# A change to a kernel

A Trainium2 kernel in Tile. Each change is traced through the code before it is run; then its result is given, and at the end why.

## The inputs

From the reference program:

~~~python
kernel_name = 'mk_gnn_ffn_d4_gnn_r16_cf23c2'
~~~

The reference program's inputs, by name, type and shape:

~~~text
x: float32 [625, 512]
src: int32 [10000]
dst: int32 [10000]
edge_weight: float32 [10000]
L0_gnn_W: float32 [512, 512]
L0_gnn_b: float32 [512]
L0_ffn_ln1_g: float32 [512]
L0_ffn_ln1_b: float32 [512]
L0_ffn_Wq: float32 [512, 512]
L0_ffn_bq: float32 [512]
L0_ffn_Wk: float32 [512, 512]
L0_ffn_bk: float32 [512]
L0_ffn_Wv: float32 [512, 512]
L0_ffn_bv: float32 [512]
L0_ffn_Wo: float32 [512, 512]
L0_ffn_bo: float32 [512]
L0_ffn_gate_W: float32 [512, 8]
L0_ffn_gate_b: float32 [8]
L0_ffn_W1: float32 [8, 512, 2048]
L0_ffn_b1: float32 [8, 2048]
L0_ffn_W2: float32 [8, 2048, 512]
L0_ffn_b2: float32 [8, 512]
L1_gnn_W: float32 [512, 512]
L1_gnn_b: float32 [512]
L1_ffn_ln_g: float32 [512]
L1_ffn_ln_b: float32 [512]
L1_ffn_wg_group: float32 [512, 4]
L1_ffn_wg_inner: float32 [4, 512, 8]
L1_ffn_W1: float32 [4, 8, 512, 128]
L1_ffn_b1: float32 [4, 8, 128]
L1_ffn_W2: float32 [4, 8, 128, 512]
L1_ffn_b2: float32 [4, 8, 512]
L1_ffn_gln_g: float32 [4, 512]
L1_ffn_gln_b: float32 [4, 512]
L2_gnn_gate_W: float32 [512, 4]
L2_gnn_gate_b: float32 [4]
L2_gnn_Wl: float32 [4, 2, 512, 512]
L2_gnn_bl: float32 [4, 2, 512]
L2_gnn_Wr: float32 [4, 2, 512, 512]
L2_ffn_W_ih: float32 [4, 2048, 512]
L2_ffn_W_hh: float32 [4, 2048, 512]
L2_ffn_b_ih: float32 [4, 2048]
L2_ffn_b_hh: float32 [4, 2048]
L2_ffn_W_sel: float32 [4, 1536]
L2_ffn_b_sel: float32 [4]
L3_gnn_W1: float32 [512, 1024]
L3_gnn_b1: float32 [1024]
L3_gnn_W2: float32 [1024, 512]
L3_gnn_b2: float32 [512]
L3_ffn_pos_w: float32 [512, 1, 3]
L3_ffn_pos_b: float32 [512]
L3_ffn_qkv_w: float32 [1536, 512]
L3_ffn_qkv_b: float32 [1536]
L3_ffn_wo_w: float32 [512, 512]
L3_ffn_wo_b: float32 [512]
~~~

## The kernel

This version passes the check below. Parts that the changes do not touch are left out, as marked.

~~~python
from contextlib import ExitStack
import concourse.bass as bass
import concourse.tile as tile
from concourse import mybir
from concourse.bass import ds
from concourse._compat import with_exitstack
F32 = mybir.dt.float32
I32 = mybir.dt.int32
U32 = mybir.dt.uint32
AF = mybir.ActivationFunctionType
ALU = mybir.AluOpType
AX = mybir.AxisListType
ET = mybir.EngineType
PSUM = bass.MemoryType.PSUM
DRAM = bass.MemoryType.DRAM
N, D, P, NT = 625, 512, 125, 5
KC = D // 128
HALVES = ((0, 313), (313, 312))
EDGES = 10000
EC = EDGES // P
EPS = 1e-5
NEG = -3.0e38
FAR = -1.0e30
HEADS = 8
STEPS = 25
BLOCKS = N // STEPS
class Ctx:
    def __init__(self, tc, ins, out, stack):
        self.tc, self.nc, self.ins, self.out = tc, tc.nc, ins, out
        nc = tc.nc
        pool = lambda name, bufs, **k: stack.enter_context(tc.tile_pool(name=name, bufs=bufs, **k))
# ... lines 32 to 34 left out
        self.dram = pool("scratch", 1, space=DRAM)
        self.iota = self.keep.tile([128, N], F32, name="iota")
        nc.gpsimd.iota(self.iota, pattern=[[1, N]], base=0, channel_multiplier=0,
                       allow_small_or_imprecise_dtypes=True)
        part = self.keep.tile([128, 1], F32, name="part")
        nc.gpsimd.iota(part, pattern=[[0, 1]], base=0, channel_multiplier=1,
                       allow_small_or_imprecise_dtypes=True)
        self.ident = self.keep.tile([128, 128], F32, name="ident")
        nc.vector.tensor_scalar(self.ident, self.iota[:, :128], part, None, op0=ALU.is_equal)
        self.ones = self.keep.tile([128, 128], F32, name="ones")
        nc.vector.memset(self.ones, 1.0)
        self.x = self.keep.tile([P, NT, D], F32, name="x")
        nc.sync.dma_start(self.x, ins["x"].rearrange("(t p) d -> p t d", p=P))
        self.graph = {
            k: self.dram.tile([P, NT, N], F32, name=f"graph_{k}") for k in ("weighted", "mean", "sym")
        }
    def weight(self, src, a):
        t = self.weights.tile([128, 2048], F32, name="w")
        v = t.rearrange("p (a b) -> p a b", a=a)
        self.nc.sync.dma_start(v, src)
        return v
    def row_bcast(self, pool, src, n, name, bufs=None):
        t = pool.tile([128, n], F32, name=name, **({"bufs": bufs} if bufs else {}))
        self.nc.scalar.dma_start(t, bass.AP(tensor=src.tensor, offset=src.offset, ap=[[0, 128], [1, n]]))
        return t
    def columns(self, pool, ps, src, n, name):
        rows = self.small.tile([128, 128], F32, name="rows")
        self.nc.scalar.dma_start(rows[:n], src)
        return self.flip(pool, ps, rows, n, name)
    def flip(self, pool, ps, rows, n, name):
        pt = ps.tile([128, 512], F32, name="pt")
        self.nc.tensor.transpose(pt[:, :n], rows[:n], self.ident[:n, :n])
        t = pool.tile([128, n], F32, name=name)
        self.nc.vector.tensor_copy(t, pt[:, :n])
        return t
    def rsqrt(self, out, v, shape):
        nc = self.nc
        s = self.small.tile(shape, F32, name="rs_s", tag=f"rs_s{shape[-1]}")
        nc.scalar.activation(s, v, AF.Sqrt)
        nc.vector.reciprocal(out, s)
        nc.vector.tensor_mul(s, out, out)
        nc.vector.tensor_mul(s, s, v)
        nc.vector.tensor_scalar(s, s, -0.5, 1.5, op0=ALU.mult, op1=ALU.add)
        nc.vector.tensor_mul(out, out, s)
    def layernorm(self, dst, src, g=None, b=None):
        nc = self.nc
        st = self.small.tile([P, NT, 6], F32, name="ln_st")
        mv = self.small.tile([P, NT, 2], F32, name="ln_mv")
# ... lines 83 to 85 left out
        v = self.small.tile([P, NT], F32, name="ln_v")
        nc.vector.tensor_scalar_add(v, mv[:, :, 1], EPS)
        r = self.small.tile([P, NT], F32, name="ln_r")
# ... lines 89 to 95 left out
    def feature_major(self, ps, dst, src):
        nc = self.nc
        for t in range(NT):
            pt = ps.tile([128, 512], F32, name="pt")
            for k in range(KC):
                nc.tensor.transpose(pt[:, k * P:(k + 1) * P], src[:, t, k * 128:(k + 1) * 128],
                                    self.ident[:P, :P])
            self.copy(t, dst[:, :, t * P:(t + 1) * P], pt[:, :KC * P].rearrange("p (k n) -> p k n", k=KC))
    def copy(self, turn, dst, src):
        if turn % 2:
            self.nc.scalar.copy(dst, src)
        else:
            self.nc.vector.tensor_copy(dst, src)
    def top8(self, values, n, pool):
        nc = self.nc
        mx = pool.tile([P, n, 8], F32, name="top_v")
        at = pool.tile([P, n, 8], U32, name="top_i")
        for i in range(n):
            nc.vector.max(mx[:, i], values[:, i])
            nc.vector.max_index(at[:, i], mx[:, i], values[:, i])
        atf = pool.tile([P, n, 8], F32, name="top_f")
        nc.vector.tensor_copy(atf, at)
        return mx, atf
    def one_hot(self, out, atf, i, weight, n):
        nc = self.nc
        cols = self.iota[:P, None, :8].to_broadcast([P, n, 8])
        nc.vector.tensor_tensor(out, cols, atf[:, :, i:i + 1].to_broadcast([P, n, 8]), ALU.is_equal)
        nc.vector.tensor_tensor(out, out, weight.to_broadcast([P, n, 8]), ALU.mult)
    def load_graph(self, pool, kind):
        m = pool.tile([P, NT, N], F32, name=f"m_{kind}")
        self.nc.sync.dma_start(m, self.graph[kind])
        return m
    def aggregate(self, out, m, t, h, start=True, stop=True):
        for s in range(NT):
            self.nc.tensor.matmul(out, m[:, s, t * P:(t + 1) * P], h[:, s, :],
                                  start=start and s == 0, stop=stop and s == NT - 1)
    def aggregate_T(self, ps, dst, m, h):
        for f in range(KC):
            for i, (n0, w) in enumerate(HALVES):
                pa = ps.tile([128, 512], F32, name="pa")
                for s in range(NT):
                    self.nc.tensor.matmul(pa[:, :w], h[:, s, f * 128:(f + 1) * 128], m[:, s, n0:n0 + w],
                                          start=s == 0, stop=s == NT - 1)
                self.copy(i, dst[:, f, n0:n0 + w], pa[:, :w])
    def linear(self, out, xT, t, w, start=True, stop=True):
        k_n = w.shape[1]
        for k in range(k_n):
            self.nc.tensor.matmul(out, xT[:, k, t * P:(t + 1) * P], w[:, k, :],
                                  start=start and k == 0, stop=stop and k == k_n - 1)
    def linear_T(self, out, xT, n0, w, wt, c, start=True, stop=True):
        k_n = wt.shape[1]
        for k in range(k_n):
            self.nc.tensor.matmul(out, wt[:, k, c * 128:(c + 1) * 128], xT[:, k, n0:n0 + w],
                                  start=start and k == 0, stop=stop and k == k_n - 1)
    def attention(self, qT, kT, v, oT, scale, topk):
        nc, tc = self.nc, self.tc
        with ExitStack() as st:
            E = st.enter_context
            work = E(tc.tile_pool(name="att", bufs=2))
            stat = E(tc.tile_pool(name="att_stat", bufs=4))
            ps_s = E(tc.tile_pool(name="att_ps_s", bufs=2, space=PSUM))
            ps_t = E(tc.tile_pool(name="att_ps_t", bufs=1, space=PSUM))
            ps_o = E(tc.tile_pool(name="att_ps_o", bufs=2, space=PSUM))
            for h in range(HEADS):
                c, r = h // 2, (h % 2) * 64
                pT = work.tile([P, NT, N], F32, name="pT")
                for t in range(NT):
                    s = ps_s.tile([P, 1024], F32, name="s")
# ... lines 164 to 166 left out
                    m8 = stat.tile([P, 8], F32, name="m8")
                    nc.vector.max(m8, s[:, :N])
                    nm = stat.tile([P, 1], F32, name="nm")
                    nc.vector.tensor_scalar_mul(nm, m8[:, 0:1], -scale)
                    p = work.tile([P, N], F32, name="p")
                    tot = stat.tile([P, 1], F32, name="tot")
                    if topk:
                        nc.scalar.activation(p, s[:, :N], AF.Exp, bias=nm, scale=scale)
                        rest = work.tile([P, N], F32, name="rest")
                        nc.vector.match_replace(rest, m8, s[:, :N], NEG)
                        n8 = stat.tile([P, 8], F32, name="n8")
# ... lines 178 to 183 left out
                    rt = stat.tile([P, 1], F32, name="rt")
                    nc.vector.reciprocal(rt, tot)
                    nc.gpsimd.tensor_scalar(p, p, rt, None, op0=ALU.mult)
                    pt = ps_t.tile([P, 2, 512], F32, name="ptr")
# ... lines 188 to 193 left out
                for i, (n0, w) in enumerate(HALVES):
                    o = ps_o.tile([128, 512], F32, name="o")
# ... lines 196 to 199 left out
def graph_and_L0_gnn(C):
    nc, tc, I = C.nc, C.tc, C.ins
    with ExitStack() as st:
        E = st.enter_context
        pool = E(tc.tile_pool(name="g", bufs=1))
        hot = E(tc.tile_pool(name="g_hot", bufs=3))
        src = pool.tile([P, 2, EC], I32, name="edge_i")
        nc.sync.dma_start(src[:, 0], I["src"].rearrange("(p c) -> p c", p=P))
        nc.sync.dma_start(src[:, 1], I["dst"].rearrange("(p c) -> p c", p=P))
        ew = pool.tile([P, EC], F32, name="edge_w")
        nc.sync.dma_start(ew, I["edge_weight"].rearrange("(p c) -> p c", p=P))
        ef = pool.tile([P, 2, EC], F32, name="edge_f")
        nc.vector.tensor_copy(ef, src)
        count = pool.tile([P, NT, N], F32, name="count")
        weighted = pool.tile([P, NT, N], F32, name="weighted")
        with tc.tile_pool(name="g_ps", bufs=1, space=PSUM) as ps:
            for n0, w in ((0, 209), (209, 208), (417, 208)):
                acc = [ps.tile([P, 2, w], F32, name=f"edge_ps{t}", tag=f"edge_ps{t}") for t in range(NT)]
                for c in range(EC):
                    hs = hot.tile([P, N], F32, name="hot_src")
                    nc.vector.tensor_scalar(hs, C.iota[:P], ef[:, 0, c:c + 1], None, op0=ALU.is_equal)
                    hd = hot.tile([P, 2, w], F32, name="hot_dst", tag="hot_dst")
# ... lines 222 to 231 left out
        with tc.tile_pool(name="g_ps2", bufs=2, space=PSUM) as ps:
            dcol = pool.tile([P, NT], F32, name="dcol")
            nc.vector.reduce_sum(dcol, count, axis=AX.X)
            nc.vector.tensor_scalar_add(dcol, dcol, 1.0)
            scol = pool.tile([P, NT], F32, name="scol")
            C.rsqrt(scol, dcol, [P, NT])
            drow = pool.tile([P, N], F32, name="drow")
            for n0, w in HALVES:
                pr = ps.tile([128, 512], F32, name="pt")
# ... lines 241 to 244 left out
            inv = pool.tile([P, N], F32, name="inv")
            nc.vector.tensor_scalar_max(inv, drow, 1.0)
            nc.vector.reciprocal(inv, inv)
            m = pool.tile([P, NT, N], F32, name="m")
            nc.vector.tensor_mul(m, count, inv[:, None, :].to_broadcast([P, NT, N]))
            nc.sync.dma_start(C.graph["mean"], m)
            def symmetric(m, col, row):
                sq = C.small.tile([P, NT], F32, name="sq")
                nc.vector.tensor_mul(sq, col, col)
                for t in range(NT):
                    nc.vector.scalar_tensor_tensor(m[:, t], count[:, t], col[:, t:t + 1], row,
                                                   op0=ALU.mult, op1=ALU.mult)
                    diag = m[:, t, t * P:(t + 1) * P]
                    nc.vector.scalar_tensor_tensor(diag, C.ident[:P, :P], sq[:, t:t + 1], diag,
                                                   op0=ALU.mult, op1=ALU.add)
            nc.vector.tensor_scalar_add(drow, drow, 1.0)
            trow = pool.tile([P, N], F32, name="trow")
            C.rsqrt(trow, drow, [P, N])
            tcol = pool.tile([P, NT], F32, name="tcol")
            for t in range(NT):
                junk = C.small.tile([P, P], F32, name="junk")
                nc.vector.scalar_tensor_tensor(junk, C.ident[:P, :P], 1.0, trow[:, t * P:(t + 1) * P],
                                               op0=ALU.mult, op1=ALU.mult, accum_out=tcol[:, t:t + 1])
            sym = pool.tile([P, NT, N], F32, name="weighted")
            symmetric(sym, tcol, trow)
            nc.sync.dma_start(C.graph["sym"], sym)
            srow = pool.tile([P, N], F32, name="srow")
            for t in range(NT):
                dg = C.small.tile([P, P], F32, name="junk")
                nc.vector.tensor_scalar(dg, C.ident[:P, :P], scol[:, t:t + 1], None, op0=ALU.mult)
                pr = ps.tile([128, 512], F32, name="pt")
                nc.tensor.matmul(pr[:P, :P], C.ones[:P, :P], dg, start=True, stop=True)
                nc.vector.tensor_copy(srow[:, t * P:(t + 1) * P], pr[:P, :P])
            m0 = pool.tile([P, NT, N], F32, name="m")
            symmetric(m0, scol, srow)
            xn = pool.tile([P, NT, D], F32, name="xn")
            C.layernorm(xn, C.x)
            xT = pool.tile([128, KC, N], F32, name="xT")
# ... lines 283 to 285 left out
            h = pool.tile([P, NT, D], F32, name="h")
            for t in range(NT):
                ph = ps.tile([P, D], F32, name="ph")
                C.linear(ph, xT, t, w)
                nc.vector.tensor_add(h[:, t], ph, bias[:P])
            for t in range(NT):
                po = ps.tile([P, D], F32, name="ph")
                C.aggregate(po, m0, t, h)
                nc.vector.scalar_tensor_tensor(C.x[:, t], po, 0.0, C.x[:, t], op0=ALU.max, op1=ALU.add)
def L0_ffn(C):
    nc, tc, I = C.nc, C.tc, C.ins
    E8, FF = 8, 2048
    W = lambda name: I["L0_ffn_" + name]
    with ExitStack() as st:
        E = st.enter_context
        pool = E(tc.tile_pool(name="a", bufs=1))
        xn = pool.tile([P, NT, D], F32, name="xn")
        C.layernorm(xn, C.x)
        t_tok = pool.tile([P, NT, D], F32, name="t_tok")
        with ExitStack() as st2:
            apool = st2.enter_context(tc.tile_pool(name="aa", bufs=1))
            oT = apool.tile([128, KC, N], F32, name="oT")
            qT = apool.tile([128, KC, N], F32, name="qT")
            kT = apool.tile([128, KC, N], F32, name="kT")
            v = apool.tile([P, NT, D], F32, name="v")
            with tc.tile_pool(name="a_ps", bufs=2, space=PSUM) as ps:
                xT = apool.tile([128, KC, N], F32, name="xT")
                C.feature_major(ps, xT, xn)
                for dst, w, b in ((qT, "Wq", "bq"), (kT, "Wk", "bk")):
                    wt = C.weight(W(w).rearrange("(k p) n -> p k n", p=128), KC)
                    col = C.columns(pool, ps, W(b).rearrange("(c p) -> c p", p=128), KC, "col_" + b)
                    for c in range(KC):
                        for n0, n in HALVES:
                            pq = ps.tile([128, 512], F32, name="pq")
# ... lines 320 to 324 left out
                for t in range(NT):
                    pv = ps.tile([P, D], F32, name="pv")
# ... lines 327 to 329 left out
            with tc.tile_pool(name="a_ps2", bufs=2, space=PSUM) as ps:
                wt = C.weight(W("Wo").rearrange("(k p) n -> p k n", p=128), KC)
                bo = C.row_bcast(pool, W("bo"), D, "bias", 2)
                for t in range(NT):
                    po = ps.tile([P, D], F32, name="po")
# ... lines 335 to 340 left out
        tT = pool.tile([128, KC, N], F32, name="tT")
        sel = pool.tile([P, NT, E8], F32, name="sel")
        out = pool.tile([P, NT, D], F32, name="xn")
        with tc.tile_pool(name="a_ps3", bufs=2, space=PSUM) as ps:
            C.feature_major(ps, tT, t_tok)
            gw = pool.tile([128, KC, E8], F32, name="gw")
            nc.scalar.dma_start(gw, W("gate_W").rearrange("(k p) e -> p k e", p=128))
            gb = C.row_bcast(pool, W("gate_b"), E8, "gb")
            pg = ps.tile([P, NT, E8], F32, name="pg")
            for t in range(NT):
                C.linear(pg[:, t], tT, t, gw)
            pr = pool.tile([P, NT, E8], F32, name="probs")
            nc.vector.tensor_tensor(pr, pg, gb[:P, None, :].to_broadcast([P, NT, E8]), ALU.add)
            mx = pool.tile([P, NT], F32, name="gmax")
# ... lines 355 to 362 left out
            selT = pool.tile([E8, NT, P], F32, name="selT")
            b2 = pool.tile([E8, D], F32, name="b2")
            nc.scalar.dma_start(b2, W("b2"))
            for t in range(NT):
                pt = ps.tile([128, 512], F32, name="pt")
                nc.tensor.transpose(pt[:E8, :P], sel[:, t], C.ident[:P, :P])
                nc.vector.tensor_copy(selT[:, t], pt[:E8, :P])
                po = ps.tile([P, D], F32, name="po")
# ... lines 371 to 373 left out
        with ExitStack() as st2:
            E2 = st2.enter_context
            hid_pool = E2(tc.tile_pool(name="a_hid", bufs=3))
            ps_h = E2(tc.tile_pool(name="a_ps_h", bufs=3, space=PSUM))
            ps_o = E2(tc.tile_pool(name="a_ps_o", bufs=1, space=PSUM))
            for e in range(E8):
                acc = [ps_o.tile([P, D], F32, name=f"eo{t}") for t in range(NT)]
                for q in range(4):
                    w1 = C.weight(W("W1")[e, :, q * 512:(q + 1) * 512].rearrange("(k p) n -> p k n", p=128), KC)
                    w2 = C.weight(W("W2")[e, q * 512:(q + 1) * 512, :].rearrange("(k p) n -> p k n", p=128), KC)
                    for c in range(4):
                        f = q * 4 + c
                        hid = hid_pool.tile([128, N], F32, name="hid")
                        for n0, n in HALVES:
                            ph = ps_h.tile([128, 512], F32, name="ph")
# ... lines 389 to 399 left out
def L1_gnn(C):
    nc, tc, I = C.nc, C.tc, C.ins
    with ExitStack() as st:
        E = st.enter_context
        pool = E(tc.tile_pool(name="b", bufs=1))
        ps = E(tc.tile_pool(name="b_ps", bufs=2, space=PSUM))
        m = C.load_graph(pool, "weighted")
        xn = pool.tile([P, NT, D], F32, name="xn")
        C.layernorm(xn, C.x)
        xT = pool.tile([128, KC, N], F32, name="xT")
# ... lines 410 to 412 left out
        h = pool.tile([P, NT, D], F32, name="h")
        for t in range(NT):
            ph = ps.tile([P, D], F32, name="ph")
            C.linear(ph, xT, t, w)
            C.copy(t, h[:, t], ph)
        for t in range(NT):
            po = ps.tile([P, D], F32, name="ph")
            C.aggregate(po, m, t, h)
            y = pool.tile([P, D], F32, name="y", bufs=2)
# ... lines 422 to 424 left out
def L1_ffn(C):
    nc, tc, I = C.nc, C.tc, C.ins
    G, EX, NG = 4, 8, 5
    W = lambda name: I["L1_ffn_" + name]
    with ExitStack() as st:
        E = st.enter_context
        pool = E(tc.tile_pool(name="c", bufs=1))
        xin = pool.tile([P, NT, D], F32, name="xin")
        C.layernorm(xin, C.x)
        z = pool.tile([P, NT, D], F32, name="z")
        C.layernorm(z, xin, C.row_bcast(pool, W("ln_g"), D, "ln_g"), C.row_bcast(pool, W("ln_b"), D, "ln_b"))
        zT = pool.tile([128, KC, N], F32, name="zT")
        lg = pool.tile([P, NT, NG, EX], F32, name="lg")
        nc.vector.memset(lg, FAR)
        with tc.tile_pool(name="c_ps", bufs=2, space=PSUM) as ps:
            xT = pool.tile([128, KC, N], F32, name="xT")
            C.feature_major(ps, xT, xin)
            C.feature_major(ps, zT, z)
            wg = pool.tile([128, KC, G], F32, name="wg")
            nc.scalar.dma_start(wg, W("wg_group").rearrange("(k p) g -> p k g", p=128))
            wi = pool.tile([128, KC, G, EX], F32, name="wi")
            for g in range(G):
                nc.scalar.dma_start(wi[:, :, g], W("wg_inner")[g].rearrange("(k p) e -> p k e", p=128))
            for t in range(NT):
                pg = ps.tile([P, G], F32, name="pg")
                C.linear(pg, xT, t, wg)
                nc.vector.tensor_copy(lg[:, t, G, :G], pg)
                pi = ps.tile([P, G * EX], F32, name="pi")
# ... lines 453 to 457 left out
        s0 = pool.tile([P, n, 1], F32, name="s0")
        s1 = pool.tile([P, n, 1], F32, name="s1")
# ... lines 460 to 464 left out
        gate = pool.tile([P, n, EX], F32, name="gate")
        second = pool.tile([P, n, EX], F32, name="second")
# ... lines 467 to 469 left out
        out = pool.tile([P, NT, D], F32, name="xT")
        moe = pool.tile([P, NT, D], F32, name="moe")
        y = pool.tile([P, NT, D], F32, name="y")
        rows = E(tc.tile_pool(name="c_rows", bufs=2))
        hid_pool = E(tc.tile_pool(name="c_hid", bufs=3))
        ps_h = E(tc.tile_pool(name="c_ps_h", bufs=3, space=PSUM))
        ps_o = E(tc.tile_pool(name="c_ps_o", bufs=3, space=PSUM))
        ps_t = E(tc.tile_pool(name="c_ps_t", bufs=1, space=PSUM))
        for g in range(G):
            b2 = rows.tile([EX, D], F32, name="b2")
# ... lines 480 to 482 left out
            for t in range(NT):
                pt = ps_t.tile([EX, P], F32, name="ptg")
                nc.tensor.transpose(pt, gate[:, t * NG + g], C.ident[:P, :P])
                gT = rows.tile([EX, P], F32, name="gT")
                nc.vector.tensor_copy(gT, pt)
                po = ps_o.tile([P, D], F32, name="po")
                nc.tensor.matmul(po, gT, b2, start=True, stop=True)
                nc.vector.tensor_add(moe[:, t], po, z[:, t])
            for e4 in range(EX // 4):
                w1 = C.weights.tile([128, 4, KC, 128], F32, name="w")
# ... lines 493 to 495 left out
                for e in range(4):
                    ex = e4 * 4 + e
                    hid = hid_pool.tile([128, N], F32, name="hid")
                    for n0, w in HALVES:
                        ph = ps_h.tile([128, 512], F32, name="ph")
# ... lines 501 to 503 left out
                    for t in range(NT):
                        po = ps_o.tile([P, D], F32, name="po")
# ... lines 506 to 518 left out
def L2_gnn(C):
    nc, tc, I = C.nc, C.tc, C.ins
    EX = 4
    W = lambda name: I["L2_gnn_" + name]
    with ExitStack() as st:
        E = st.enter_context
        pool = E(tc.tile_pool(name="d", bufs=1))
        m = C.load_graph(pool, "mean")
        xn = pool.tile([P, NT, D], F32, name="xn")
        C.layernorm(xn, C.x)
        xT = pool.tile([128, KC, N], F32, name="xT")
        aT = pool.tile([128, KC, N], F32, name="aT")
        with tc.tile_pool(name="d_ps", bufs=2, space=PSUM) as ps:
            C.feature_major(ps, xT, xn)
            gw = pool.tile([128, KC, EX], F32, name="gw")
            nc.scalar.dma_start(gw, W("gate_W").rearrange("(k p) e -> p k e", p=128))
            gb = C.row_bcast(pool, W("gate_b"), EX, "gb")
            pg = ps.tile([P, NT, EX], F32, name="pg")
            for t in range(NT):
                C.linear(pg[:, t], xT, t, gw)
            pr = pool.tile([P, NT, 8], F32, name="probs")
            nc.vector.memset(pr, -1.0)
            p4 = pool.tile([P, NT, EX], F32, name="p4")
            nc.vector.tensor_tensor(p4, pg, gb[:P, None, :].to_broadcast([P, NT, EX]), ALU.add)
            mx = pool.tile([P, NT], F32, name="gmax")
# ... lines 544 to 550 left out
            gate = pool.tile([P, NT, 8], F32, name="gate")
            second = pool.tile([P, NT, 8], F32, name="second")
# ... lines 553 to 557 left out
        work = E(tc.tile_pool(name="d_work", bufs=2))
        ps_h = E(tc.tile_pool(name="d_ps_h", bufs=3, space=PSUM))
        ps_o = E(tc.tile_pool(name="d_ps_o", bufs=4, space=PSUM))
        for e in range(EX):
            wl, wr = (C.weight(W(n)[e, 0].rearrange("(k p) n -> p k n", p=128), KC) for n in ("Wl", "Wr"))
            hT = work.tile([128, KC, N], F32, name="hT")
            for c in range(KC):
                for n0, w in HALVES:
                    ph = ps_h.tile([128, 512], F32, name="ph")
# ... lines 567 to 572 left out
            hw = work.tile([P, NT, D], F32, name="hw")
            for t in range(NT):
                po = ps_o.tile([P, D], F32, name="po")
                C.linear(po, hT, t, wl)
                C.copy(t, hw[:, t], po)
            for t in range(NT):
                po = ps_o.tile([P, D], F32, name="po")
                C.linear(po, hT, t, wr, stop=False)
                C.aggregate(po, m, t, hw, start=False)
                y = work.tile([P, D], F32, name="y")
# ... lines 583 to 585 left out
def L2_ffn(C):
    nc, tc, I = C.nc, C.tc, C.ins
    S = 4
    W = lambda name: I["L2_ffn_" + name]
    ORDER = (1, 0, 2, 3)
    gx = C.dram.tile([BLOCKS, S, 4, 128, STEPS * 4], F32, name="gx")
    xs = C.dram.tile([BLOCKS, STEPS * 8], F32, name="xs")
    with ExitStack() as st:
        E = st.enter_context
        pool = E(tc.tile_pool(name="e", bufs=1))
        whh = pool.tile([128, S, KC, 4 * D], F32, name="whh")
# ... lines 597 to 602 left out
        wx = pool.tile([128, KC, 8], F32, name="wx")
        nc.scalar.dma_start(wx, W("WselT")[:, 8:12])
        wsel = pool.tile([128, 2, 4, 8], F32, name="wsel")
# ... lines 606 to 609 left out
        with ExitStack() as st2:
            E2 = st2.enter_context
            p2 = E2(tc.tile_pool(name="e_in", bufs=1))
            ps = E2(tc.tile_pool(name="e_ps", bufs=2, space=PSUM))
            xT = p2.tile([128, KC, N], F32, name="xT")
            xn = p2.tile([P, NT, D], F32, name="xn", tag="gates", bufs=2)
            C.layernorm(xn, C.x)
            C.feature_major(ps, xT, xn)
            b = p2.tile([16, 2, D], F32, name="b")
# ... lines 619 to 621 left out
            pt = ps.tile([128, 512], F32, name="pt")
            for s in range(4):
                nc.tensor.transpose(pt[:, s * 16:s * 16 + 16], b[:, 0, s::4], C.ident[:16, :16])
            bias = p2.tile([128, 64], F32, name="bias")
            nc.vector.tensor_copy(bias, pt[:, :64])
            sel = p2.tile([P, NT, 8], F32, name="sel")
            bsel = p2.tile([128, 8], F32, name="bsel")
# ... lines 629 to 631 left out
            for t in range(NT):
                pt = ps.tile([128, 512], F32, name="pt")
# ... lines 634 to 637 left out
            nc.scalar.dma_start(xs.rearrange("b (u e) -> (b u) e", e=8).rearrange("(t p) e -> p t e", p=P), sel)
            for e in range(S):
                for g, q in enumerate(ORDER):
                    w = C.weight(W("WihT")[e, :, q * 512:(q + 1) * 512].rearrange("(k p) n -> p k n", p=128), KC)
                    gt = p2.tile([128, N, 4], F32, name="gt", tag="gates", bufs=2)
                    for s in range(4):
                        for i, (n0, n) in enumerate(HALVES):
                            pg = ps.tile([128, 512], F32, name="pg", bufs=4)
# ... lines 646 to 656 left out
        with ExitStack() as st2:
            E2 = st2.enter_context
            state = E2(tc.tile_pool(name="e_state", bufs=1))
            hist = state.tile([128, N, KC], F32, name="hist")
            with tc.tile_pool(name="e_ps2", bufs=1, space=PSUM) as ps:
                recurrence(C, state, ps, whh, wsel, gx, xs, hist)
            with tc.tile_pool(name="e_ps3", bufs=2, space=PSUM) as ps:
                for t in range(NT):
                    pt = ps.tile([P, D], F32, name="pt")
                    for s in range(KC):
                        nc.tensor.transpose(pt[:, s * 128:(s + 1) * 128], hist[:, t * P:(t + 1) * P, s], C.ident)
                    xv = C.x[:, t].rearrange("p (u s) -> p s u", s=4)
                    nc.vector.tensor_add(xv, xv, pt.rearrange("p (s u) -> p s u", s=4))
def recurrence(C, pool, ps, whh, wsel, gx, xs, hist):
    nc, tc = C.nc, C.tc
    S = 4
    t_ = lambda shape, name, dtype=F32: pool.tile(shape, dtype, name=name)
    gxb = [t_([128, S * 4, STEPS, 4], f"gxb{i}") for i in range(2)]
    xsb = [t_([1, STEPS * 8], f"xsb{i}") for i in range(2)]
    zero = t_([128, KC], "zero")
    col = t_([128, 4, 4, 32], "col")
    ga = t_([128, 4, 4], "ga")
    sg = t_([128, 3, 4], "sg")
    cg = t_([128, 2, 4], "cg")
    prod = t_([128, 2, 4], "prod")
    th = t_([128, 4], "th")
    mx, ix = t_([1, 8], "mx"), t_([1, 8], "ix", U32)
    pa = ps.tile([128, 512], F32, name="pa")
    lg = [ps.tile([1, 8], F32, name=f"lg{i}") for i in range(2)]
    nc.vector.memset(zero, 0.0)
    nc.vector.memset(cg, 0.0)
    nc.vector.memset(pa, 0.0)
    one = C.ones[0:1, 0:1]
    names = "a ga g c th h lg ix ta pr mx".split()
    sem = {k: nc.alloc_semaphore(f"lstm_{k}") for k in names}
    loaded = [nc.alloc_semaphore(f"lstm_dma{i}") for i in range(2)]
    with tc.tile_critical():
        with nc.Block() as block:
            @block.sync
            def _(sync):
                for b in range(BLOCKS):
                    if b >= 2:
                        sync.wait_ge(sem["h"], (b - 1) * STEPS)
                    sync.dma_start(gxb[b % 2].rearrange("p a u c -> p a (u c)"),
                                   gx[b].rearrange("s q p f -> p (s q) f")).then_inc(loaded[b % 2], 16)
                    sync.dma_start(xsb[b % 2], xs[b:b + 1]).then_inc(loaded[b % 2], 16)
            @block.tensor
            def _(pe):
                for t in range(N):
                    b, u = divmod(t, STEPS)
                    if u == 0:
                        pe.wait_ge(loaded[b % 2], 32 * (b // 2 + 1))
                    h = hist[:, t - 1] if t else zero
                    l = lg[t % 2]
                    pe.matmul(l, one, xsb[b % 2][:, u * 8:u * 8 + 8], start=True, stop=False)
                    if t:
                        pe.wait_ge(sem["c"], t)
                    for s in range(KC):
                        pe.matmul(l, cg[:, 0, s:s + 1], wsel[:, 1, s], start=False, stop=False)
                    if t:
                        pe.wait_ge(sem["h"], t)
                    for s in range(KC):
                        m = pe.matmul(l, h[:, s:s + 1], wsel[:, 0, s], start=False, stop=s == KC - 1)
                    m.then_inc(sem["lg"])
                    pe.wait_ge(sem["ix"], t + 1)
                    cell = nc.values_load(ix[0:1, 0:1], engines=(ET.PE,), min_val=0, max_val=S - 1,
                                          skip_runtime_bounds_check_because="the argmax of four")
                    def gates(e):
                        for s in range(KC):
                            for j in range(4):
                                m = pe.matmul(pa[32 * j:32 * j + 1], h[:, s:s + 1],
                                              whh[:, e, s, j * 512:j * 512 + 512],
                                              start=s == 0, stop=s == KC - 1)
                        m.then_inc(sem["a"])
                    with pe.If(cell < 2):
                        with pe.If(cell < 1):
                            gates(0)
                        with pe.Else():
                            gates(1)
                    with pe.Else():
                        with pe.If(cell < 3):
                            gates(2)
                        with pe.Else():
                            gates(3)
            @block.scalar
            def _(act):
                for t in range(N):
                    act.wait_ge(sem["ga"], t + 1)
                    act.activation(sg, ga[:, 0:3], AF.Sigmoid)
                    act.activation(cg[:, 1], ga[:, 3], AF.Tanh).then_inc(sem["g"])
                    act.wait_ge(sem["c"], t + 1)
                    act.activation(th, cg[:, 0], AF.Tanh).then_inc(sem["th"])
            @block.vector
            def _(dve):
                for t in range(N):
                    b, u = divmod(t, STEPS)
                    if u == 0:
                        dve.wait_ge(loaded[b % 2], 32 * (b // 2 + 1))
                    gxs = gxb[b % 2].rearrange("p (e g) u c -> p e g u c", e=S)
                    dve.wait_ge(sem["lg"], t + 1)
                    dve.max(mx, lg[t % 2]).then_inc(sem["mx"])
                    dve.wait_ge(sem["mx"], t + 1)
                    dve.max_index(ix, mx, lg[t % 2]).then_inc(sem["ix"])
                    dve.wait_ge(sem["ix"], t + 1)
                    cell = nc.values_load(ix[0:1, 0:1], engines=(ET.DVE,), min_val=0, max_val=S - 1,
                                          skip_runtime_bounds_check_because="the argmax of four")
                    dve.wait_ge(sem["a"], t + 1)
                    dve.transpose(col, pa.rearrange("p (g r s) -> p g s r", g=4, s=4)).then_inc(sem["ta"])
                    dve.wait_ge(sem["ta"], t + 1)
                    dve.tensor_tensor(ga, col[:, :, :, 0],
                                      gxs[:, ds(cell, 1), :, u, :].rearrange("p a g c -> p (a g) c"),
                                      ALU.add).then_inc(sem["ga"])
                    dve.wait_ge(sem["g"], t + 1)
                    dve.tensor_tensor(prod, sg[:, 0:2], cg, ALU.mult).then_inc(sem["pr"])
                    dve.wait_ge(sem["pr"], t + 1)
                    dve.tensor_tensor(cg[:, 0], prod[:, 0], prod[:, 1], ALU.add).then_inc(sem["c"])
                    dve.wait_ge(sem["th"], t + 1)
                    dve.tensor_tensor(hist[:, t], th, sg[:, 2], ALU.mult).then_inc(sem["h"])
        nc.gpsimd.drain()
        for k in list(sem.values()) + loaded:
            nc.gpsimd.sem_clear(k)
def L3_gnn(C):
    nc, tc, I = C.nc, C.tc, C.ins
    W = lambda name: I["L3_gnn_" + name]
    K2 = 8
    with ExitStack() as st:
        E = st.enter_context
        pool = E(tc.tile_pool(name="f", bufs=1))
        ps = E(tc.tile_pool(name="f_ps", bufs=2, space=PSUM))
        m = C.load_graph(pool, "sym")
        xn = pool.tile([P, NT, D], F32, name="xn")
        C.layernorm(xn, C.x)
        aT = pool.tile([128, KC, N], F32, name="aT")
        C.aggregate_T(ps, aT, m, xn)
        b1 = C.columns(pool, ps, W("b1").rearrange("(c p) -> c p", p=128), K2, "b1")
        b2 = C.row_bcast(pool, W("b2"), D, "b2")
        hT = pool.tile([128, K2, N], F32, name="hT")
        for j in range(2):
            w1 = C.weight(W("W1")[:, j * 512:(j + 1) * 512].rearrange("(k p) n -> p k n", p=128), KC)
            for c in range(4):
                for n0, w in HALVES:
                    ph = ps.tile([128, 512], F32, name="pa")
                    C.linear_T(ph[:, :w], aT, n0, w, w1, c)
                    nc.scalar.activation(hT[:, j * 4 + c, n0:n0 + w], ph[:, :w], AF.Relu,
                                         bias=b1[:, j * 4 + c:j * 4 + c + 1])
        w2 = [C.weight(W("W2")[j * 512:(j + 1) * 512, :].rearrange("(k p) n -> p k n", p=128), KC) for j in range(2)]
        hw = pool.tile([P, NT, D], F32, name="hw")
        for t in range(NT):
            po = ps.tile([P, D], F32, name="po")
            C.linear(po, hT[:, 0:4], t, w2[0], stop=False)
            C.linear(po, hT[:, 4:8], t, w2[1], start=False)
            C.copy(t, hw[:, t], po)
        for t in range(NT):
            po = ps.tile([P, D], F32, name="po")
            C.aggregate(po, m, t, hw)
            y = pool.tile([P, D], F32, name="y", bufs=2)
            nc.vector.tensor_add(y, po, b2[:P])
            nc.vector.scalar_tensor_tensor(C.x[:, t], y, 0.0, C.x[:, t], op0=ALU.max, op1=ALU.add)
def L3_ffn(C):
    nc, tc, I = C.nc, C.tc, C.ins
    W = lambda name: I["L3_ffn_" + name]
    with ExitStack() as st:
        E = st.enter_context
        pool = E(tc.tile_pool(name="h", bufs=1))
        qT = pool.tile([128, KC, N], F32, name="qT")
        kT = pool.tile([128, KC, N], F32, name="kT")
        v = pool.tile([P, NT, D], F32, name="v")
        oT = pool.tile([128, KC, N], F32, name="oT")
        with tc.tile_pool(name="h_ps", bufs=2, space=PSUM) as ps:
            xn = pool.tile([P, NT, D], F32, name="xn")
            C.layernorm(xn, C.x)
            xT = pool.tile([128, KC, N], F32, name="xT")
            C.feature_major(ps, xT, xn)
            pw = pool.tile([128, KC, 3], F32, name="pw")
            nc.scalar.dma_start(pw, W("pos_w").rearrange("(k p) c -> p k c", p=128))
            pb = C.columns(pool, ps, W("pos_b").rearrange("(k p) -> k p", p=128), KC, "pb")
            yT = pool.tile([128, KC, N], F32, name="yT")
# ... lines 834 to 842 left out
            for j, dst in enumerate((qT, kT)):
                w = C.weight(W("qkv_wT")[:, j * 512:(j + 1) * 512].rearrange("(k p) n -> p k n", p=128), KC)
                for c in range(KC):
                    for n0, n in HALVES:
                        pq = ps.tile([128, 512], F32, name="pq")
# ... lines 848 to 852 left out
            for t in range(NT):
                pv = ps.tile([P, D], F32, name="pv")
# ... lines 855 to 857 left out
        with tc.tile_pool(name="h_ps2", bufs=2, space=PSUM) as ps:
            w = C.weight(W("wo_wT").rearrange("(k p) n -> p k n", p=128), KC)
            bo = C.row_bcast(pool, W("wo_b"), D, "bo")
            for t in range(NT):
                po = ps.tile([P, D], F32, name="po")
# ... lines 863 to 865 left out
PHASES = [graph_and_L0_gnn, L0_ffn, L1_gnn, L1_ffn, L2_gnn, L2_ffn, L3_gnn, L3_ffn]
@with_exitstack
def kernel_body(ctx: ExitStack, tc: tile.TileContext, ins, out: bass.AP):
    C = Ctx(tc, ins, out, ctx)
    for phase in PHASES:
        phase(C)
    rows = out.rearrange("(t p) d -> t p d", p=P)
    for t in range(NT):
        tc.nc.sync.dma_start(rows[t], C.x[:, t])
# ... lines 875 to 878 left out
    def gates(name):
        v = a.pop(name)
        v = v.reshape(4, 4, D, *v.shape[2:])
        return np.stack([v[:, 0], v[:, 1], v[:, 3], v[:, 2]], axis=1).reshape(4, 4 * D, *v.shape[3:])
# ... lines 883 to 894 left out
def kernel(**inputs):
# ... lines 896 to 899 left out
    for name, a in laid_out(inputs).items():
        arrays[f"in_{name}_dram"] = a
        ins[name] = nc.dram_tensor(f"in_{name}_dram", a.shape, mybir.dt.from_np(a.dtype), kind="ExternalInput").ap()
    out = nc.dram_tensor("out_0_dram", (N, D), F32, kind="ExternalOutput").ap()
# ... lines 904 to 908 left out
~~~

## The check

Each version is built for the chip and then run in the instruction-level simulator with its race detector on. The run must end, and the outputs must be finite and agree with the reference within bounds. A version can fail by a data race, a semaphore race, a deadlock, NaN or inf, wrong values, a read of memory that it has not written, or a refusal by the build. The simulator fills memory that was never written with NaN and refuses most reads of bytes that still belong to an earlier tile. Tile gives a tile its slot at its first write; tiles of one tag take their slots in the order in which the code first writes them, while other ready work may be reordered; a deadlock over slots is found when the kernel is built.

## Change 1, to the kernel above

~~~diff
--- before.py
+++ after.py
@@ -587,9 +587,9 @@
     nc, tc, I = C.nc, C.tc, C.ins
     S = 4
     W = lambda name: I["L2_ffn_" + name]
-    ORDER = (1, 0, 2, 3)
+    ORDER = (1, 0, 3, 2)
     gx = C.dram.tile([BLOCKS, S, 4, 128, STEPS * 4], F32, name="gx")
-    xs = C.dram.tile([BLOCKS, STEPS * 8], F32, name="xs")
+    xs = C.dram.tile([1, N * 8 + 8], F32, name="xs")
     with ExitStack() as st:
         E = st.enter_context
         pool = E(tc.tile_pool(name="e", bufs=1))
@@ -635,7 +635,8 @@
                 nc.vector.tensor_add(sel[:, t], pt[:P, :8], bsel[:P])
             nc.vector.memset(sel[0:1, 0, 0:1], 0.0)
             nc.vector.memset(sel[0:1, 0, 1:8], FAR)
-            nc.scalar.dma_start(xs.rearrange("b (u e) -> (b u) e", e=8).rearrange("(t p) e -> p t e", p=P), sel)
+            nc.scalar.dma_start(xs[0, :N * 8].rearrange("(t p e) -> p t e", p=P, e=8), sel)
+            nc.scalar.dma_start(xs[:, N * 8:], sel[0:1, 0])
             for e in range(S):
                 for g, q in enumerate(ORDER):
                     w = C.weight(W("WihT")[e, :, q * 512:(q + 1) * 512].rearrange("(k p) n -> p k n", p=128), KC)
@@ -657,14 +658,14 @@
         with ExitStack() as st2:
             E2 = st2.enter_context
             state = E2(tc.tile_pool(name="e_state", bufs=1))
-            hist = state.tile([128, N, KC], F32, name="hist")
+            hist = state.tile([128, N + 1, KC], F32, name="hist")
             with tc.tile_pool(name="e_ps2", bufs=1, space=PSUM) as ps:
                 recurrence(C, state, ps, whh, wsel, gx, xs, hist)
             with tc.tile_pool(name="e_ps3", bufs=2, space=PSUM) as ps:
                 for t in range(NT):
                     pt = ps.tile([P, D], F32, name="pt")
                     for s in range(KC):
-                        nc.tensor.transpose(pt[:, s * 128:(s + 1) * 128], hist[:, t * P:(t + 1) * P, s], C.ident)
+                        nc.tensor.transpose(pt[:, s * 128:(s + 1) * 128], hist[:, 1 + t * P:1 + (t + 1) * P, s], C.ident)
                     xv = C.x[:, t].rearrange("p (u s) -> p s u", s=4)
                     nc.vector.tensor_add(xv, xv, pt.rearrange("p (s u) -> p s u", s=4))
 def recurrence(C, pool, ps, whh, wsel, gx, xs, hist):
@@ -672,62 +673,69 @@
     S = 4
     t_ = lambda shape, name, dtype=F32: pool.tile(shape, dtype, name=name)
     gxb = [t_([128, S * 4, STEPS, 4], f"gxb{i}") for i in range(2)]
-    xsb = [t_([1, STEPS * 8], f"xsb{i}") for i in range(2)]
-    zero = t_([128, KC], "zero")
-    col = t_([128, 4, 4, 32], "col")
-    ga = t_([128, 4, 4], "ga")
-    sg = t_([128, 3, 4], "sg")
+    xsb = [t_([1, STEPS * 8 + 8], f"xsb{i}") for i in range(2)]
+    xrow = t_([1, 8], "xrow")
+    hT = t_([128, KC], "hT")
+    col_a, col_o = t_([128, 3, 4, 32], "col_a"), t_([128, 4, 32], "col_o")
+    ga, go = t_([128, 3, 4], "ga"), t_([128, 4], "go")
+    sfi, so = t_([128, 2, 4], "sfi"), t_([128, 4], "so")
     cg = t_([128, 2, 4], "cg")
     prod = t_([128, 2, 4], "prod")
     th = t_([128, 4], "th")
     mx, ix = t_([1, 8], "mx"), t_([1, 8], "ix", U32)
-    pa = ps.tile([128, 512], F32, name="pa")
-    lg = [ps.tile([1, 8], F32, name=f"lg{i}") for i in range(2)]
-    nc.vector.memset(zero, 0.0)
+    pa = ps.tile([128, 384], F32, name="pa")
+    po = ps.tile([128, 128], F32, name="po")
+    lg = ps.tile([1, 8], F32, name="lg")
+    nc.vector.memset(hT, 0.0)
     nc.vector.memset(cg, 0.0)
     nc.vector.memset(pa, 0.0)
+    nc.vector.memset(po, 0.0)
     one = C.ones[0:1, 0:1]
-    names = "a ga g c th h lg ix ta pr mx".split()
+    names = "x lg mx ix st a ta ga fig o to ao pr c th h".split()
     sem = {k: nc.alloc_semaphore(f"lstm_{k}") for k in names}
+    nums = [getattr(v, "num", v) for v in sem.values()]
+    assert nums == list(range(nums[0], nums[0] + len(nums))), nums
+    every = range(nums[0], nums[0] + len(nums))
     loaded = [nc.alloc_semaphore(f"lstm_dma{i}") for i in range(2)]
+    free = [nc.alloc_semaphore(f"lstm_free{i}") for i in range(2)]
     with tc.tile_critical():
         with nc.Block() as block:
             @block.sync
             def _(sync):
                 for b in range(BLOCKS):
                     if b >= 2:
-                        sync.wait_ge(sem["h"], (b - 1) * STEPS)
+                        sync.wait_ge(free[b % 2], b // 2)
                     sync.dma_start(gxb[b % 2].rearrange("p a u c -> p a (u c)"),
                                    gx[b].rearrange("s q p f -> p (s q) f")).then_inc(loaded[b % 2], 16)
-                    sync.dma_start(xsb[b % 2], xs[b:b + 1]).then_inc(loaded[b % 2], 16)
+                    sync.dma_start(xsb[b % 2], xs[0:1, b * STEPS * 8:(b + 1) * STEPS * 8 + 8]
+                                   ).then_inc(loaded[b % 2], 16)
             @block.tensor
             def _(pe):
-                for t in range(N):
-                    b, u = divmod(t, STEPS)
-                    if u == 0:
-                        pe.wait_ge(loaded[b % 2], 32 * (b // 2 + 1))
-                    h = hist[:, t - 1] if t else zero
-                    l = lg[t % 2]
-                    pe.matmul(l, one, xsb[b % 2][:, u * 8:u * 8 + 8], start=True, stop=False)
-                    if t:
-                        pe.wait_ge(sem["c"], t)
+                with pe.Fori(0, N):
+                    pe.wait_ge(sem["x"], 1)
+                    pe.matmul(lg, one, xrow, start=True, stop=False)
+                    pe.wait_ge(sem["c"], 1)
                     for s in range(KC):
-                        pe.matmul(l, cg[:, 0, s:s + 1], wsel[:, 1, s], start=False, stop=False)
-                    if t:
-                        pe.wait_ge(sem["h"], t)
+                        pe.matmul(lg, cg[:, 0, s:s + 1], wsel[:, 1, s], start=False, stop=False)
+                    pe.wait_ge(sem["h"], 1)
                     for s in range(KC):
-                        m = pe.matmul(l, h[:, s:s + 1], wsel[:, 0, s], start=False, stop=s == KC - 1)
+                        m = pe.matmul(lg, hT[:, s:s + 1], wsel[:, 0, s], start=False, stop=s == KC - 1)
                     m.then_inc(sem["lg"])
-                    pe.wait_ge(sem["ix"], t + 1)
+                    pe.wait_ge(sem["ix"], 1)
                     cell = nc.values_load(ix[0:1, 0:1], engines=(ET.PE,), min_val=0, max_val=S - 1,
                                           skip_runtime_bounds_check_because="the argmax of four")
                     def gates(e):
-                        for s in range(KC):
-                            for j in range(4):
-                                m = pe.matmul(pa[32 * j:32 * j + 1], h[:, s:s + 1],
-                                              whh[:, e, s, j * 512:j * 512 + 512],
-                                              start=s == 0, stop=s == KC - 1)
-                        m.then_inc(sem["a"])
+                        for out, c0, n, name in ((pa, 0, 384, "a"), (po, 384, 128, "o")):
+                            for s in range(KC):
+                                for j in range(4):
+                                    m = pe.matmul(out[32 * j:32 * j + 1], hT[:, s:s + 1],
+                                                  whh[:, e, s, j * 512 + c0:j * 512 + c0 + n],
+                                                  start=s == 0, stop=s == KC - 1)
+                                    if name == "a" and s == 1 and j == 0:
+                                        m.then_inc(sem["st"])
+                                if name == "a" and s == 0:
+                                    pe.sem_clear(every)
+                            m.then_inc(sem[name])
                     with pe.If(cell < 2):
                         with pe.If(cell < 1):
                             gates(0)
@@ -740,40 +748,58 @@
                             gates(3)
             @block.scalar
             def _(act):
-                for t in range(N):
-                    act.wait_ge(sem["ga"], t + 1)
-                    act.activation(sg, ga[:, 0:3], AF.Sigmoid)
-                    act.activation(cg[:, 1], ga[:, 3], AF.Tanh).then_inc(sem["g"])
-                    act.wait_ge(sem["c"], t + 1)
+                with act.Fori(0, N):
+                    act.wait_ge(sem["ga"], 1)
+                    act.activation(sfi, ga[:, 0:2], AF.Sigmoid).then_inc(sem["ga"], -1)
+                    act.activation(cg[:, 1], ga[:, 2], AF.Tanh).then_inc(sem["fig"])
+                    act.wait_ge(sem["ao"], 1)
+                    act.activation(so, go, AF.Sigmoid)
+                    act.wait_ge(sem["c"], 1)
                     act.activation(th, cg[:, 0], AF.Tanh).then_inc(sem["th"])
             @block.vector
             def _(dve):
-                for t in range(N):
-                    b, u = divmod(t, STEPS)
-                    if u == 0:
-                        dve.wait_ge(loaded[b % 2], 32 * (b // 2 + 1))
+                wait = lambda k: dve.wait_ge(sem[k], 1)
+                for b in range(BLOCKS):
+                    dve.wait_ge(loaded[b % 2], 32 * (b // 2 + 1))
                     gxs = gxb[b % 2].rearrange("p (e g) u c -> p e g u c", e=S)
-                    dve.wait_ge(sem["lg"], t + 1)
-                    dve.max(mx, lg[t % 2]).then_inc(sem["mx"])
-                    dve.wait_ge(sem["mx"], t + 1)
-                    dve.max_index(ix, mx, lg[t % 2]).then_inc(sem["ix"])
-                    dve.wait_ge(sem["ix"], t + 1)
-                    cell = nc.values_load(ix[0:1, 0:1], engines=(ET.DVE,), min_val=0, max_val=S - 1,
-                                          skip_runtime_bounds_check_because="the argmax of four")
-                    dve.wait_ge(sem["a"], t + 1)
-                    dve.transpose(col, pa.rearrange("p (g r s) -> p g s r", g=4, s=4)).then_inc(sem["ta"])
-                    dve.wait_ge(sem["ta"], t + 1)
-                    dve.tensor_tensor(ga, col[:, :, :, 0],
-                                      gxs[:, ds(cell, 1), :, u, :].rearrange("p a g c -> p (a g) c"),
-                                      ALU.add).then_inc(sem["ga"])
-                    dve.wait_ge(sem["g"], t + 1)
-                    dve.tensor_tensor(prod, sg[:, 0:2], cg, ALU.mult).then_inc(sem["pr"])
-                    dve.wait_ge(sem["pr"], t + 1)
-                    dve.tensor_tensor(cg[:, 0], prod[:, 0], prod[:, 1], ALU.add).then_inc(sem["c"])
-                    dve.wait_ge(sem["th"], t + 1)
-                    dve.tensor_tensor(hist[:, t], th, sg[:, 2], ALU.mult).then_inc(sem["h"])
+                    if b == 0:
+                        dve.tensor_copy(xrow, xsb[0][:, 0:8]).then_inc(sem["x"])
+                        dve.memset(cg, 0.0).then_inc(sem["c"])
+                        dve.memset(hT, 0.0).then_inc(sem["h"])
+                    with dve.Fori(0, STEPS) as u:
+                        wait("lg")
+                        dve.max(mx, lg).then_inc(sem["mx"])
+                        wait("mx")
+                        dve.max_index(ix, mx, lg).then_inc(sem["ix"])
+                        wait("st").then_inc(sem["st"], -1)
+                        cell = nc.values_load(ix[0:1, 0:1], engines=(ET.DVE,), min_val=0, max_val=S - 1,
+                                              skip_runtime_bounds_check_because="the argmax of four")
+                        dve.tensor_copy(xrow, xsb[b % 2][:, ds(u * 8 + 8, 8)]).then_inc(sem["x"])
+                        dve.tensor_copy(hist[:, ds(u + b * STEPS, 1)].rearrange("p a k -> p (a k)"), hT)
+                        wait("a")
+                        dve.transpose(col_a, pa.rearrange("p (g r s) -> p g s r", g=3, s=4)).then_inc(sem["ta"])
+                        wait("ta")
+                        dve.tensor_tensor(ga, col_a[:, :, :, 0],
+                                          gxs[:, ds(cell, 1), 0:3, ds(u, 1), :].rearrange("p a g u c -> p (a g) (u c)"),
+                                          ALU.add).then_inc(sem["ga"])
+                        wait("o")
+                        dve.transpose(col_o, po.rearrange("p (r s) -> p s r", s=4)).then_inc(sem["to"])
+                        wait("fig")
+                        dve.tensor_tensor(prod, sfi, cg, ALU.mult).then_inc(sem["pr"])
+                        wait("to")
+                        dve.tensor_tensor(go, col_o[:, :, 0],
+                                          gxs[:, ds(cell, 1), 3, ds(u, 1), :].rearrange("p a u c -> p (a u c)"),
+                                          ALU.add).then_inc(sem["ao"])
+                        wait("pr")
+                        dve.tensor_tensor(cg[:, 0], prod[:, 0], prod[:, 1], ALU.add).then_inc(sem["c"])
+                        wait("th")
+                        dve.tensor_tensor(hT, th, so, ALU.mult).then_inc(sem["h"])
+                    if b < BLOCKS - 2:
+                        dve.drain().then_inc(free[b % 2])
+                dve.wait_ge(sem["h"], 1)
+                dve.tensor_copy(hist[:, N], hT)
         nc.gpsimd.drain()
-        for k in list(sem.values()) + loaded:
+        for k in list(sem.values()) + loaded + free:
             nc.gpsimd.sem_clear(k)
 def L3_gnn(C):
     nc, tc, I = C.nc, C.tc, C.ins
~~~

### Trace

1. Hunks in order.
   - `ORDER` becomes (1,0,3,2), and `xs` becomes [1, 5008] in DRAM.
   - `sel` is stored to xs[0,:5000], plus an 8-element tail.
   - `hist` has N+1 columns and is read from 1+t*P.
   - State tiles: `xsb` 208 wide; new `xrow`, `hT`, `col_a`/`col_o`, `go`, `sfi`/`so`; `ga` narrowed to three gates. PSUM holds `pa` 384, `po` 128 and one `lg`.
   - 16 semaphores whose numbers are asserted consecutive, plus `free[0..1]`.
   - Sync waits on `free`.
   - PE, ACT and DVE run in `Fori` loops with waits at 1, and PE clears all 16 each step.
   - A tail copy fills hist[:, N], and the final clears include `free`.

2. Gate order. The host helper stacks v0, v1, v3, v2, that is i, f, o, g. The old `ORDER` gives f, i, o, g; the new one gives f, i, g, o. `sfi` takes ga[:,0:2] = f, i, tanh takes ga[:,2] = g, and `go` uses gx index 3 = o. For `whh`, columns j*512+384 to +511 are gate position 3. The `whh` load (597-602) and the bias and store lines (646-656) are left out, so whether they follow `ORDER` cannot be read here. The printed gx loop enumerates `ORDER`.

3. Block shapes. `pa.rearrange("p (g r s) -> p g s r", g=3, s=4)` gives 3*32*4 = 384, matching `col_a` [128,3,4,32]. For `po`, 32*4 = 128 matches `col_o` [128,4,32]. After the 32x32 block transpose, col_a[32j+r, g, s, 0] = pa[32j, g*128+r*4+s], the mapping of the old code restricted to three gates. The gx slices give [128,3,4] and [128,4], equal to `ga` and `go`.

4. `xs` indices. b=0 reads 0:208, b=12 reads 2400:2608, b=24 reads 4800:5008, the last element. Elements 5000:5008 come from `sel[0:1, 0]`, set by the two memsets, so they are finite. Step u copies `ds(u * 8 + 8, 8)`; u=24 gives 200:208, inside `xsb`. That is the row of the next step, so step 25 starts with the row copied in block 0. Step 0 gets xsb[0][:, 0:8].

5. `hist` indices. Step t writes column t from `hT` before `hT` changes, so column 0 is zero and column t is h(t-1). Column 625 is written after the last `h`. The reads take 1..125 up to 501..625. All were written.

6. Can the clear erase a live increment? At step 0, DVE raises x, c and h to 1. PE waits for all three, raises lg, DVE raises mx and waits for it, then raises ix, and PE waits ix. Then PE issues the four s=0 matmuls and clears. DVE stands at `wait("st")`, ACT at `act.wait_ge(sem["ga"], 1)`. `st` is raised by the s=1, j=0 matmul, issued after the clear. Nothing is in flight. The clear is a sequencer operation that need not wait for the s=0 matmuls, but those carry no increment, and the lg increment has already been consumed through ix.

7. Middle step, t=300. Left at 1 from t=299 before the clear: a, ta, fig, o, to, ao, pr, c, th, h, x. Of these, PE waits on x, c and h before the clear; the rest were waited on in step 299 by DVE (a, ta, fig, o, to, pr, th) or ACT (ao, c), all ahead of the `h` increment PE waits for. ACT's wait on c precedes `th`, which precedes `h`. lg, mx and ix were cleared in step 299 after use, so their waits at 300 need fresh increments.

8. Which waits could pass on stale values before the clear? ACT loops to `ga` early, and DVE reaches `st` early. Both are lowered: `then_inc(sem["ga"], -1)` on the sigmoid and `wait("st").then_inc(sem["st"], -1)`. The ga decrement precedes `fig` on ACT's FIFO; ACT then waits on c, which DVE raises only after `fig`. Thus ga is 0 when ACT returns. The st decrement is made by DVE before its later increments, and PE's next clear follows `h`. ACT's `ao` and `c` waits come after a new `ga`, which comes after `a`, issued after the clear; the initial c=1 is gone by then too.

9. SBUF hazards. `xrow` is overwritten after `st`; the Trainium skill's tensor-engine page says matmuls complete in program order, so the `lg` matmuls have read it. `ix` on DVE: its own ix wait is gone, but PE's wait on ix precedes `st`, so max_index has landed. `hT` is rewritten after `o`, the last matmul that reads it; the hist copy of `hT` reads the value whose `h` PE waited on before `lg`. `prod` waits pr, `col_a` waits ta, `col_o` waits to, `mx` waits mx. The same-engine read-after-write hazard named on the vector-engine page is thereby covered. The prior `cg[:,0]` write reaches `prod` through c, lg and the DVE wait on lg.
   `so` is written before `th` on ACT and read after `wait("th")`; it is next overwritten after `ao` of the following step, after `h`. `go` and `ga` are rewritten only after ACT's earlier reads, implied by `th`.

10. PSUM. Three tiles occupy three banks. While DVE transposes `pa`, PE writes `po`, another bank. While DVE reads `po`, PE may start the next `lg`; DVE's max_index on `lg` finished before x was raised. PE rewrites `pa` and `po` after ix of the next step, beyond ta and to. Each quadrant's group starts at s=0; the unwritten partitions hold the memset zeros. Single `lg` group per step: start on xrow, stop at the last hT. No collision arises.

11. Deadlock check. ACT gives `fig` before waiting `ao`; DVE raises `ao` before `c`; PE gives a and o without waits between. No cycle. `free`: b=24 needs free[0] >= 12, with drains at b=0,2,..,22 being 12; b=23 needs free[1] >= 11, with 1,3,..,21 being 11. The `drain` completes the reads before the increment. Each loaded wait is for the full 32 of its pair, and the next pair on that semaphore is gated by `free`.

12. End. After t=624 x stays at 1 without a waiter, DVE waits h and copies to hist[:, N]; then the Block closes and gpsimd clears. The unconsumed x increment precedes later DVE work, including that wait.

13. Space. `col` splits into equal bytes; the other growth is little more than a hundred bytes, and the `e_in` pool that held this region before (10000 for `xT` plus two 10240 slots and `b` 4096) is larger than `e_state` (two gxb of 6400, hist 10016, small tiles). PSUM remains three banks.

14. Builder questions: consecutive numbers from `alloc_semaphore`, `sem_clear` of a range, an increment of -1, and `Fori` on one engine. The Trainium skill does not say. `names` has 16 entries allocated in a row before `loaded`, which suits the assertion.

15. Weighing. No fault is found in the printed lines. The riskiest new access is the per-step clear of all 16 semaphores, closed by PE's waits on h and ix before it and the `st` handshake after it. The left-out uses of `ORDER` and the builder's acceptance keep some doubt. A pass is expected.

Verdict before the run: it passes the check (chance of passing: 77 in 100).

### Result

The version passed the check. It also gave the right result on a Trainium2 chip.

## Why change 1 passed

A near version failed with a data race:

~~~text
RaceCondition: Single-core race (core 0)
WRITE(so_1126) without proper synchronization with prior op READ(so_1126) which is DVE instruction #118, but this WRITE is only synchronized with DVE instructions through #117.
Prior Instruction I-1437 : DVE TensorTensor wait:S[lstm_th]>=1 out=[dt.float32@hT_1120_set:[[4, 128], [1, 4]]] in=[dt.float32@th_1129_set:[[4, 128], [1, 4]], dt.float32@so_1126_set:[[4, 128], [1, 4]]] op=AluOpType.mult  update:S[lstm_h]++1
Current Instruction I-1398 : ACT Activation wait:S[lstm_ao]>=1 out=[dt.float32@so_1126_set:[[4, 128], [1, 4]]] in=[dt.float32@go_1124_set:[[4, 128], [1, 4]], 0, 1, 0] func=ActivationFunctionType.Sigmoid 
~~~

From that version to this one:

~~~diff
--- before.py
+++ after.py
@@ -751,7 +751,6 @@
                 with act.Fori(0, N):
                     act.wait_ge(sem["ga"], 1)
-                    act.activation(sfi, ga[:, 0:2], AF.Sigmoid)
+                    act.activation(sfi, ga[:, 0:2], AF.Sigmoid).then_inc(sem["ga"], -1)
                     act.activation(cg[:, 1], ga[:, 2], AF.Tanh).then_inc(sem["fig"])
-                    act.wait_ge(sem["st"], 1)
                     act.wait_ge(sem["ao"], 1)
                     act.activation(so, go, AF.Sigmoid)
@@ -773,5 +772,5 @@
                         wait("mx")
                         dve.max_index(ix, mx, lg).then_inc(sem["ix"])
-                        wait("st")
+                        wait("st").then_inc(sem["st"], -1)
                         cell = nc.values_load(ix[0:1, 0:1], engines=(ET.DVE,), min_val=0, max_val=S - 1,
                                               skip_runtime_bounds_check_because="the argmax of four")
@@ -891,5 +890,5 @@
                 nc.gpsimd.tensor_add(C.x[:, t], C.x[:, t], bo[:P])
                 nc.vector.tensor_add(C.x[:, t], C.x[:, t], po)
-PHASES = [L2_ffn]
+PHASES = [graph_and_L0_gnn, L0_ffn, L1_gnn, L1_ffn, L2_gnn, L2_ffn, L3_gnn, L3_ffn]
 @with_exitstack
 def kernel_body(ctx: ExitStack, tc: tile.TileContext, ins, out: bass.AP):
~~~

The per-step `pe.sem_clear(every)` comes only after the next step's `ix`, so values left by step t-1 remain when ACT and DVE start step t. Two decrements keep those values from being accepted.

`act.activation(sfi, ga[:, 0:2], AF.Sigmoid).then_inc(sem["ga"], -1)` takes `ga` to 0. The sigmoid precedes `fig` on ACT, and DVE raises `c` only after `fig`. ACT therefore returns to a zero `ga`, which only an add made after the clear can raise; by then `ao` and `c` are cleared too. `wait("st").then_inc(sem["st"], -1)` does the same for DVE, so `x` is not raised ahead of the clear.

The near version had neither decrement. ACT waited on `ga`, `st` and `ao`, all of which could still be 1. It could run the next step's sigmoid into `so` while DVE's `tensor_tensor(hT, th, so, ALU.mult)` was still reading it. The message names that pair: I-1398, with `wait:S[lstm_ao]>=1`, is ordered only through DVE #117, while I-1437 is #118. The extra ACT wait on `st` gave no protection, since `st` was itself stale.

The deciding rule comes from the code: a wait at 1 orders nothing of the current step if the previous step's 1 can satisfy it. The message confirms it for `ao`. A DVE failure from a stale `st` was not run.

The trace in hindsight. The forecast was right. Step 8 decided it, by asking which waits could pass on values left from before the clear and closing `ga` and `st` with their decrements. Step 9 closed the very pair in the message: `so` "is next overwritten after `ao` of the following step, after `h`". The sums in steps 4, 11 and 13 recount correctly.

Step 2 left open whether the unprinted `whh` load and bias lines follow `ORDER`; the correct result settles that. Step 14 left open the consecutive semaphore numbers, the range clear, the -1 increment and `Fori`; the build, the simulator run and the chip run settle those for this kernel.

To carry over. When counted waits become waits at 1 with a bulk clear inside each loop trip, list the semaphores still at 1 when each engine starts the next trip. Check that every wait it can reach before the clear is on one already lowered, or is meant to take the earlier trip's increment as PE's waits on `x`, `c` and `h` are. DVE's first wait, on `lg`, was already lowered, yet its later wait on `st` still needed the decrement. A second wait on an equally stale semaphore protects nothing.
